# Graph attention, sorted-correlation pooling and a gated expert feed-forward over image tokens

A Trainium2 kernel in raw Bass, and a series of changes to it. Each change is traced through the code, then its result is given.

`prepare` normalises tokens, stores them transposed to `xnt_d`, and stores to `hk_d` the same tokens already combined by the first matrix of a 128-wire sorting network. `pool_rows` handles 64 pairs of 128-token tiles: the tensor engine correlates a pair with all 4096 keys of its image and runs the network as matmuls, while the scalar engine's `ACT.Abs` between ticks turns each sum and difference into what the next matrix needs for a maximum and a minimum. The vector engine merges the sorted groups further, and `pick` gathers chosen ranks into `pooled` for the normalisation, attention table and experts of the previous pair. Two slots `z[0]` and `z[1]` alternate, with `fe_ready` and `fe_copied` counting ticks between tensor and scalar engine. The gpsimd queue of `pool_rows` scatters edges by tile; later blocks take a segment maximum and sum, and combine the expert outputs with the gates.

## The inputs

The reference program's inputs, by name, type and shape:

~~~text
x: float32 [4, 64, 64, 256]
L0_ffn_W_gat: float32 [256, 16]
L0_ffn_att_src: float32 [4, 4]
L0_ffn_att_dst: float32 [4, 4]
L0_ffn_b_gat: float32 [16]
L0_ffn_ln_gamma: float32 [16]
L0_ffn_ln_beta: float32 [16]
L0_ffn_W1: float32 [4, 256, 512]
L0_ffn_b1: float32 [4, 512]
L0_ffn_W2: float32 [4, 512, 256]
L0_ffn_b2: float32 [4, 256]
L0_ffn_edge_index: int32 [2, 1048576]
~~~

## The kernel

This version passes the check below. Parts that the changes do not touch are left out, as marked.

~~~python
import numpy as np
import concourse.bass as bass
from concourse import mybir
F32 = mybir.dt.float32
BF16 = mybir.dt.bfloat16
I32 = mybir.dt.int32
ALU = mybir.AluOpType
ACT = mybir.ActivationFunctionType
AX = mybir.AxisListType
P = 128
IMAGES, SIDE, D = 4, 64, 256
M = SIDE * SIDE
TOKENS = IMAGES * M
TILES = TOKENS // P
PAIRS = TILES // 2
PAIRS_OF_IMAGE = M // P // 2
DC = D // P
BANK = 512
CORR_CHUNKS = M // BANK
EXPERTS, HEADS, HID = 4, 4, 512
HC = HID // P
GAT = HEADS * EXPERTS
TAB = HEADS + GAT + HEADS
LN_C_EPS, LN_T_EPS, LN_G_EPS = 1e-6, 1e-5, 1e-5
EDGES = 1048576
ECOLS = EDGES // P
ECHUNK = 512
EQ = 4
CHUNK = EQ * P
MAX_CHUNKS = EDGES // CHUNK + TILES
CHUNK_COLS = (MAX_CHUNKS + 8 + P - 1) // P
MOST_PAIRS = (MAX_CHUNKS + 3) // 4 * 2
CAPACITY = CHUNK_COLS * P * CHUNK
SENTINEL = 255
BIG = float(2 ** 21)
MASKED = -1.0e30
SUPER = P
GROUPS = SUPER // 4
SCAT = 128
SCAT_SEMS = 8
SUM_SLOTS = 4
C_IDENT, C_RANK, C_ONES, C_IOTA = 0, P, 2 * P, 3 * P
C_DIAG = 4 * P
C_FOLD = C_DIAG + 64
C_CID = C_FOLD + 16
C_WINDOW = C_CID + CHUNK_COLS
C_BEFORE = C_WINDOW + 2 * P - 1
C_PICK = C_BEFORE + 3 * GROUPS
C_LIFT = C_PICK + GROUPS
C_ALL = C_LIFT + 1
C_NET = C_ALL
WIRES = P
HALF = WIRES // 2
UNIT_GROUPS = 4
SLOTS = 2
def group_stages():
    out, p = [], 1
    while p < WIRES:
        out.append((p, 0))
        k = p // 2
        while k >= 1:
            out.append((p, k))
            k //= 2
        p *= 2
    return out
def group_pairs(p, k):
    out = []
    for at in range(0, WIRES, 2 * p):
        if k == 0:
            out += [(at + n, at + 2 * p - 1 - n) for n in range(p)]
        else:
            out += [(c + n, c + k + n) for c in range(at, at + 2 * p, 2 * k) for n in range(k)]
    return out
GROUP_STAGES = group_stages()
TICKS = len(GROUP_STAGES) + 1
BLOCK_TICKS = [t for t, (p, k) in enumerate(GROUP_STAGES) if t > 0 and 2 * p <= HALF]
assert len(BLOCK_TICKS) % 2 == 0
def group_matrices():
    out, wires = [], None
    for p, k in GROUP_STAGES:
        block = HALF if 2 * p <= HALF else WIRES
        rows = [(m // (block // 2) * block + m % (block // 2), pair) for m, pair in enumerate(group_pairs(p, k))]
        if wires is None:
            wires = np.eye(WIRES, dtype=np.float32)
        stage = np.zeros((WIRES, WIRES), np.float32)
        for r, (a, z) in rows:
            stage[:, r] = wires[:, a] + wires[:, z]
            stage[:, r + block // 2] = wires[:, a] - wires[:, z]
        out.append(stage)
        wires = np.zeros((WIRES, WIRES), np.float32)
        for r, (a, z) in rows:
            wires[r, a] = wires[r + block // 2, a] = wires[r, z] = 0.5
            wires[r + block // 2, z] = -0.5
    return out + [wires]
C_TOTAL = C_NET + TICKS * WIRES
def shape_constants():
    c = np.zeros((P, C_TOTAL), np.float32)
    r = np.arange(P)
    c[:, C_IDENT:C_IDENT + P] = np.eye(P)
    c[:, C_RANK:C_RANK + P] = (r[:, None] < r[None, :]) + BIG * np.eye(P)
    c[:, C_ONES:C_ONES + P] = 1.0
    c[:, C_IOTA:C_IOTA + P] = r[None, :]
    c[:, C_DIAG:C_DIAG + 64] = (r[:, None] // 16) == (np.arange(64)[None, :] // 8)
    c[:, C_FOLD:C_FOLD + 16] = (r[:, None] % 16) == np.arange(16)[None, :]
    c[:, C_WINDOW + P - 1] = 1.0
    c[:, C_BEFORE:C_BEFORE + 3 * GROUPS] = r[:, None] < 4 * (np.arange(3 * GROUPS) % GROUPS)[None, :]
    g = r[:3 * GROUPS]
    c[:3 * GROUPS, C_PICK:C_PICK + GROUPS] = (256.0 ** (g // GROUPS))[:, None] * (
        (g % GROUPS)[:, None] == np.arange(GROUPS)[None, :])
    c[:, C_LIFT] = np.where(r % HALF < HALF // 2, 2.0, 0.0)
    c[:, C_NET:] = np.concatenate(group_matrices(), 1)
    c[:, C_CID:C_CID + CHUNK_COLS] = r[:, None] + P * np.arange(CHUNK_COLS)[None, :]
    return c
def sort_stages():
    out, p = [], WIRES
    while p < M:
        k = p
        while k >= 1:
            out.append((p, k))
# ... lines 120 to 122 left out
STAGES = sort_stages()
N_STAGES = len(STAGES)
N_CARRIED = sum(k < p for p, k in STAGES)
# ... lines 126 to 131 left out
def carried_over(buf, p, k):
    m = 2 * p // k
    return buf.rearrange("p (n m k) -> p n m k", m=m, k=k)[:, :, 0::m - 1, :]
# ... lines 135 to 144 left out
RUNS = rank_runs()
# ... lines 146 to 151 left out
    def wait(self):
        self.engine.wait_ge(self.sem, self.base + self.n)
    def then(self, instruction):
        self.mark(instruction)
        self.wait()
class Buffers:
    pass
def build(nc, x, w_gat, att_src, att_dst, b_gat, ln_gamma, ln_beta, w1, b1, w2, b2, edges, consts, out):
    sb = nc.alloc_sbuf_tensor
    sem = nc.alloc_semaphore
    def scratch(name, shape, dt=F32):
        return nc.dram_tensor(name, shape, dt, kind="Internal").ap()
    settled = [sem(f"settled_{e}") for e in ("vector", "gpsimd", "sync", "tensor")]
    xnt_d = scratch("xnt_d", [P, DC, TOKENS])
    hk_d = scratch("hk_d", [P, DC, TOKENS])
    x2_d = scratch("x2_d", [TILES, P, D])
    y_d = scratch("y_d", [TILES, P, EXPERTS * D])
    table_d = scratch("table_d", [TOKENS, TAB])
    words_d = scratch("words_d", [P, ECOLS], I32)
    place_d = scratch("place_d", [P, ECOLS], I32)
    sorted_d = scratch("sorted_d", [CAPACITY, 1], I32)
    chunk_tile_d = scratch("chunk_tile_d", [CHUNK_COLS, P], I32)
# ... lines 174 to 193 left out
    psum = nc.alloc_psum_tensor("psum", [P, 8, BANK], F32)
# ... lines 195 to 233 left out
def prepare(nc, b):
# ... lines 235 to 274 left out
    N_E = ECOLS // ECHUNK // 2
    SUBS = ECHUNK // 64
    N_X = TILES // 8
    with nc.Block() as block:
        @block.sync
        def _(sp):
            sp.dma_start(b.cst[:], b.consts[:, 0:C_ALL]).then_inc(const_in, 16)
            sp.dma_start(b.net[:].rearrange("p t w -> p (t w)"), b.consts[:, C_NET:]).then_inc(const_in, 16)
            for n, v in enumerate((b.att_src.rearrange("h e -> (h e)"), b.att_dst.rearrange("h e -> (h e)"), b.b_gat,
                                   b.ln_gamma, b.ln_beta)):
                sp.dma_start(b.gat[:, n, :], v.rearrange("(o k) -> o k", o=1).broadcast_to([P, GAT])).then_inc(
                    const_in, 16)
            sp.dma_start(b.wtab[:, :, HEADS:HEADS + GAT], b.w_gat.rearrange("(c p) n -> p c n", p=P)).then_inc(
                const_in, 16)
            with sp.Fori(0, N_E) as i:
                for s in range(2):
                    sp.wait_ge(edges_read, (i * 2 + s) if s == 0 else i * 2)
                    col = (i * 2 + s) * ECHUNK
                    sp.dma_start(src_in[:, s, :], edges_v[0, :, bass.ds(col, ECHUNK)]).then_inc(edge_in[s], 16)
                    sp.dma_start(dst_in[:, s, :], edges_v[1, :, bass.ds(col, ECHUNK)]).then_inc(edge_in[s], 16)
            for e in range(EXPERTS):
                sp.dma_start(b.w1s[:, e], b.w1[e].rearrange("(c p) f -> p c f", p=P)).then_inc(weight_in, 16)
                sp.dma_start(b.w2s[:, e], b.w2[e].rearrange("(m p) f -> p m f", p=P)).then_inc(weight_in, 16)
                with nc.allow_non_contiguous_dma("biases by hidden unit"):
                    sp.dma_start(b.b1s[:, e, :], b.b1[e].rearrange("(m p) -> p m", p=P)).then_inc(weight_in, 16)
            sp.dma_start(b.b2s[:], b.b2[:, :]).then_inc(weight_in, 16)
            for s in range(2):
                sp.dma_start(xs[s], x_q[s]).then_inc(x_in[s], 16)
            with sp.Fori(0, N_X) as i:
                for s in range(2):
                    sp.wait_ge(turned_copied, i * 2 + s + 1)
                    tok = (i * 2 + s) * 512
                    sp.dma_start(b.xnt_d[:, :, bass.ds(tok, 512)], xt[s]).then_inc(xt_out[s], 16)
                    sp.dma_start(b.hk_d[:, :, bass.ds(tok, 512)], ht[s]).then_inc(xt_out[s], 16)
                    nxt = ((i * 2 + s + 2) % (TILES // 4))
                    sp.dma_start(xs[s], x_q[bass.ds(nxt, 1)].rearrange("o p q d -> (o p) q d")).then_inc(x_in[s], 16)
            sp.wait_ge(fill_out, 64)
            sp.wait_ge(weight_in, 16 * (3 * EXPERTS + 1))
            for s in range(2):
                sp.wait_ge(xt_out[s], 32 * N_X)
                sp.wait_ge(word_out[s], 16 * N_E)
                sp.wait_ge(x_in[s], 16 * (N_X + 1))
        @block.vector
        def _(dve):
            t = Tally(dve, dve_step)
            nc.vector.memset(b.eps[:, 0:1], LN_C_EPS)
            nc.vector.memset(b.eps[:, 1:2], LN_T_EPS)
            nc.vector.memset(b.eps[:, 2:3], LN_G_EPS)
            nc.vector.memset(fill, SENTINEL).then_inc(fill_ready, 1)
            nc.vector.memset(b.counts[:], 0.0)
            nc.vector.memset(hi_all[:, ECOLS:], 200.0)
            dve.wait_ge(const_in, 16 * 8)
            nc.vector.tensor_copy(b.rank_bf[:], b.cst[:, C_RANK:C_RANK + P])
            nc.vector.tensor_copy(b.ones_bf[:], b.ones)
            nc.vector.tensor_copy(b.order_bf[:], b.cst[:, C_WINDOW:C_ALL])
            nc.vector.tensor_copy(b.iota_bf[:], b.iota).then_inc(consts_cast, 1)
            for c in range(DC):
                for n, at_ in ((0, 0), (1, HEADS + GAT)):
                    t.then(nc.vector.tensor_tensor(tmp[:], b.wtab[:, c, HEADS:HEADS + GAT], b.gat[:, n, :], ALU.mult))
                    t.then(nc.vector.tensor_reduce(b.wtab[:, c, at_:at_ + HEADS],
                                                   tmp[:].rearrange("p (h e) -> p h e", h=HEADS), AX.X, ALU.add))
            base = t.n
            STEPS = 1
            with dve.Fori(0, N_E) as i:
                for s in range(2):
                    k = i * 2 + s
# ... lines 341 to 365 left out
            X_STEPS = 7
# ... lines 367 to 387 left out
        def _(pe):
            pe.wait_ge(consts_cast, 1)
            with pe.Fori(0, 2 * N_E) as k:
                pe.wait_ge(edges_read, k)
                for u in range(SUBS):
                    pe.wait_ge(hot_ready, k * SUBS + u + 1)
                    l16 = hot16[u % 2].rearrange("p j b -> p (j b)")
                    l8 = hot8[u % 2].rearrange("p j b -> p (j b)")
                    for g in range(8):
                        last = nc.tensor.matmul(psum[:, 0, 0:64], l16[:, g * 128:g * 128 + 128],
                                                l8[:, g * 64:g * 64 + 64], start=(u == 0 and g == 0),
                                                stop=(u == SUBS - 1 and g == 7))
                    last.then_inc(hot_used, 1)
            with pe.Fori(0, N_X) as i:
                for s in range(2):
                    k = i * 2 + s
                    pe.wait_ge(normed, k + 1)
                    pe.wait_ge(turned_copied, k)
                    for c in range(DC):
                        for q in range(4):
                            nc.tensor.transpose(psum[:, xt_bank[s][c], q * P:q * P + P],
                                                xn[s][:, q, c * P:c * P + P], b.ident)
                            last = nc.tensor.matmul(psum[:, ht_bank[s][c], q * P:q * P + P],
                                                    xn[s][:, q, c * P:c * P + P], b.net[:, 0, :], start=True,
                                                    stop=True)
                    last.then_inc(turned, 1)
        @block.scalar
        def _(act):
            act.wait_ge(fill_ready, 1)
            fr = b.sorted_d.rearrange("(a p k) o -> a p (k o)", a=4, p=P)
            for a in range(4):
                act.dma_start(fr[a], fill).then_inc(fill_out, 16)
            with act.Fori(0, N_E) as i:
                for s in range(2):
                    k = i * 2 + s
                    act.wait_ge(words_made, k + 1)
                    act.dma_start(b.words_d[:, bass.ds(k * ECHUNK, ECHUNK)], words[:, s, :]).then_inc(word_out[s], 16)
            with act.Fori(0, N_X) as i:
                for s in range(2):
                    k = i * 2 + s
                    act.wait_ge(stats_ready, k + 1)
                    nc.scalar.activation(std[:, s, :], var, ACT.Sqrt).then_inc(std_ready, 1)
                    act.wait_ge(turned, k + 1)
                    act.wait_ge(xt_out[s], i * 32)
                    for c in range(DC):
                        nc.scalar.activation(xt[s][:, c, :], psum[:, xt_bank[s][c], :], ACT.Copy)
                        last = nc.scalar.activation(ht[s][:, c, :], psum[:, ht_bank[s][c], :], ACT.Copy)
                    last.then_inc(turned_copied, 1)
def rank(nc, b):
    sem, carve, psum = b.sem, b.carve, b.psum
    hi_all = carve(0, [ECOLS + SUPER], BF16)
    at = (ECOLS + SUPER) // 2
    places = carve(at, [ECOLS])
    at += ECOLS
    hot = [carve(at, [SUPER, P], BF16),
           b.xnt[:].rearrange("p c m -> p (c m)").bitcast(BF16)[:, 0:SUPER * P].rearrange("p (j c) -> p j c", c=P)]
# ... lines 444 to 475 left out
    SUPERS = ECOLS // SUPER
    with nc.Block() as block:
# ... lines 478 to 537 left out
        def _(pe):
            pe.wait_ge(fold_ready, 1)
            nc.tensor.matmul(psum[:, 0, 0:P], b.ones, spread.rearrange("p a c -> p (a c)"), start=True,
                             stop=True).then_inc(totals_ready, 1)
            pe.wait_ge(base_ready, 1)
            def count(slot, g, bank):
# ... lines 544 to 547 left out
            def bases(k, s):
# ... lines 549 to 551 left out
                nc.tensor.matmul(psum[0:3 * GROUPS, 6, 0:P], b.ones[0:1, 0:3 * GROUPS], carry[0:1, s, :], start=False,
                                 stop=True).then_inc(base_sum_ready, 1)
                nc.tensor.matmul(psum[0:1, 7, 0:P], b.ones_bf[:, 0:1], count_bf, start=True, stop=False)
                nc.tensor.matmul(psum[0:1, 7, 0:P], b.ones[0:1, 0:1], carry[0:1, s, :], start=False,
                                 stop=True).then_inc(carry_sum_ready, 1)
            def ranks(k, s, first):
                bases(k, s)
                pe.wait_ge(digit_step, (k + 1) * 5)
                for g in range(GROUPS):
                    hs = hot[s][:, 4 * g:4 * g + 4, :]
                    out = psum[:, g % 4, :]
                    if not first or g >= 4:
                        pe.wait_ge(rank_used, k * GROUPS + (g - 3) if g >= 3 else k * GROUPS - (3 - g))
                    nc.tensor.matmul(out, pick[:, g:g + 1].broadcast_to([3 * GROUPS, P]),
                                     digits[0:3 * GROUPS, s, :].unsqueeze(1).broadcast_to([3 * GROUPS, 4, P]),
                                     start=True, stop=False)
                    for q in range(3):
                        nc.tensor.matmul(out[:, (q + 1) * P:], b.ones_bf[:],
                                         hs[:, q:q + 1, :].broadcast_to([P, 3 - q, P]), start=False, stop=False)
                    nc.tensor.matmul(out, b.rank_bf[:], hs, start=False, stop=True).then_inc(rank_ready, 1)
                    pe.wait_ge(hot_ready, (k + 1) * GROUPS + (g + 1))
                    last = count(1 - s, g, 4 + (1 - s))
# ... lines 574 to 584 left out
        def _(act):
            with act.Fori(0, SUPERS // 2) as i:
                for s in range(2):
                    k = i * 2 + s
                    act.wait_ge(count_ready, k + 1)
                    act.wait_ge(carry_sum_ready, k)
                    nc.scalar.activation(count_bf, psum[:, 4 + s, 0:P], ACT.Copy).then_inc(count_copied, 1)
                    act.wait_ge(carry_sum_ready, k + 1)
                    nc.scalar.activation(carry[0:1, 1 - s, :], psum[0:1, 7, 0:P], ACT.Copy).then_inc(carry_ready, 1)
        @block.sync
        def _(sp):
            sp.wait_ge(small_made, 1)
            with nc.allow_non_contiguous_dma("a few words"):
                sp.dma_start(b.chunk_tile_d.rearrange("q p -> p q"), tile_i).then_inc(small_out, 16)
            sp.dma_start(b.loops_d[:, :], loops_i[0:1, :]).then_inc(small_out, 16)
            for n in range(4):
                sp.wait_ge(place_made, n + 1)
                sp.dma_start(b.place_d[:, n * quarter:(n + 1) * quarter], place_i[:, n % 2, :]).then_inc(
                    place_out[n % 2], 16)
            sp.wait_ge(small_out, 32)
            for s in range(2):
                sp.wait_ge(place_out[s], 32)
def pool_rows(nc, b):
# ... lines 608 to 648 left out
    PICK_AT, ADD_AT, DEV_AT, NORM_AT = 0, 4, 7, 8
    TURN_AT, TAB_AT, EXPERT_AT = 10, 11, 14
    STEPS = 8
    UNITS = M // WIRES // UNIT_GROUPS
    ROUNDS = UNITS // SLOTS
    PER_PAIR = ROUNDS * TICKS
    LAST_FIRST = (ROUNDS - 1) * TICKS + 1
    FRONT_STEPS = N_STAGES - 2
# ... lines 657 to 659 left out
    with nc.Block() as block:
        @block.sync
        def _(sp):
            def load_rows(i):
                sp.dma_start(rows[:], b.xnt_d[:, :, bass.ds(i * (2 * P), 2 * P)]).then_inc(rows_in, 16)
            def first_stages_done(i):
                for s in range(SLOTS):
                    sp.wait_ge(fe_ready[s], i * PER_PAIR + LAST_FIRST)
            def stores(i):
# ... lines 669 to 678 left out
                sp.dma_start(x2[:], of(x_p, nxt)).then_inc(resid_in, 16)
            sp.dma_start(b.xnt[:], b.hk_d[:, :, 0:M]).then_inc(hk_in, 16)
            load_rows(0)
            sp.dma_start(x2[:], of(x_p, 0)).then_inc(resid_in, 16)
# ... lines 683 to 685 left out
            for image in range(1, IMAGES + 1):
# ... lines 687 to 691 left out
                if image < IMAGES:
                    i = PAIRS_OF_IMAGE * image - 3
                    stores(i)
                    first_stages_done(i + 2)
                    sp.dma_start(b.xnt[:], b.hk_d[:, :, image * M:(image + 1) * M]).then_inc(hk_in, 16)
                    load_rows(i + 3)
            for i in range(PAIRS - 3, PAIRS):
                stores(i)
            sp.wait_ge(resid_in, 16 * (PAIRS + 1))
            sp.wait_ge(x2_out, 16 * PAIRS)
            sp.wait_ge(tab_out, 16 * PAIRS)
            sp.wait_ge(y_out, 16 * PAIRS * EXPERTS)
        @block.tensor
        def _(pe):
            def front(i, j, t):
                if j == 0 and t == 0:
                    pe.wait_ge(hk_in, (i // PAIRS_OF_IMAGE + 1) * 16)
                    pe.wait_ge(rows_in, (i + 1) * 16)
                for s in range(SLOTS):
                    before = j * TICKS + t
                    if not (isinstance(i, int) and i == 0 and before == 0):
                        pe.wait_ge(fe_copied[s], i * PER_PAIR + before)
                        if t in BLOCK_TICKS:
                            pe.sem_inc(b.settled[3], 1)
                    bank = psum[:, 2 * s:2 * s + 2, :]
                    flat = z[s][:].rearrange("p n q -> p (n q)")
                    if t == 0:
                        for n in range(UNIT_GROUPS):
                            key = ((j * SLOTS + s) * UNIT_GROUPS + n) * WIRES
                            for c in range(DC):
                                last = nc.tensor.matmul(bank[:, n // 2, n % 2 * 2 * P:(n % 2 + 1) * 2 * P],
                                                        b.xnt[:, c, key:key + WIRES], rows[:, c, :],
                                                        start=(c == 0), stop=(c == DC - 1))
                    elif t in BLOCK_TICKS:
                        for r in range(2):
                            rr = slice(r * HALF, (r + 1) * HALF)
                            for n in range(2):
                                last = nc.tensor.matmul(psum[n * HALF:(n + 1) * HALF, 2 * s + r, :], b.net[rr, t, rr],
                                                        flat[rr, n * BANK:(n + 1) * BANK], start=True, stop=True)
                    elif t < TICKS - 1:
                        for n in range(2):
                            last = nc.tensor.matmul(bank[:, n, :], b.net[:, t, :], flat[:, n * BANK:(n + 1) * BANK],
                                                    start=True, stop=True)
                    else:
                        for g in range(2):
                            for n in range(UNIT_GROUPS):
                                last = nc.tensor.matmul(bank[:, g, n * WIRES:(n + 1) * WIRES],
                                                        z[s][:, n, g * P:(g + 1) * P], b.net[:, t, :],
                                                        start=True, stop=True)
                    last.then_inc(fe_ready[s], 1)
            def turned(i):
                pe.wait_ge(tn_ready, i + 1)
                for c in range(DC):
                    for g in range(2):
                        last = nc.tensor.transpose(psum[:, 4, (2 * c + g) * P:(2 * c + g + 1) * P],
                                                   tn[:, g, c * P:(c + 1) * P], b.ident)
                last.then_inc(tn_turned, 1)
            def table(i):
# ... lines 750 to 766 left out
            def down(i, e):
# ... lines 768 to 770 left out
                for g in range(2):
# ... lines 772 to 774 left out
                    last = nc.tensor.matmul(psum[:, 6 + g, 0:D], b.ident[0:EXPERTS, e:e + 1].broadcast_to([EXPERTS, P]),
                                            b.b2s[:, :], start=False, stop=True)
                last.then_inc(y_ready, 1)
            def period(i, has_next, has_last):
                for step in range(N_STAGES):
                    if has_last:
                        if step == TURN_AT:
                            turned(i - 1)
                        if step == TAB_AT:
                            table(i - 1)
                        for e in range(EXPERTS):
                            if step == EXPERT_AT + 4 * e:
                                up(i - 1, e)
                            if step == EXPERT_AT + 4 * e + 2:
                                down(i - 1, e)
                    if has_next:
                        for j, t in ticks_of(step):
                            front(i + 1, j, t)
            for j in range(ROUNDS):
                for t in range(TICKS):
                    front(0, j, t)
            period(0, True, False)
            period(1, True, True)
            with pe.Fori(2, PAIRS - 1) as i:
                period(i, True, True)
            period(PAIRS - 1, False, True)
            turned(PAIRS - 1)
            table(PAIRS - 1)
            for e in range(EXPERTS):
                up(PAIRS - 1, e)
                down(PAIRS - 1, e)
        @block.vector
        def _(dve):
            def residual(i):
                dve.wait_ge(picked, i + 1)
                dve.wait_ge(resid_in, (i + 1) * 16)
                t = Tally(dve, dve_step, base=i * STEPS)
# ... lines 812 to 815 left out
                dve.wait_ge(x2_ready, i + 1)
                dve.sem_inc(b.settled[0], 1)
                for g in range(2):
                    last = nc.vector.bn_aggr(mv[:, g, :], stat[:, g, :])
# ... lines 820 to 829 left out
            def sort(i, after_first):
# ... lines 831 to 833 left out
                for s, (p, k) in enumerate(STAGES):
                    for g in range(2):
# ... lines 836 to 844 left out
                        if s == 1 and after_first:
                            dve.wait_ge(picked, i)
                        nc.vector.tensor_tensor(hi_out, hi_in, lo_in, ALU.max)
                        nc.vector.tensor_tensor(lo_out, hi_in, lo_in, ALU.min).then_inc(sorted_[g], 1)
# ... lines 849 to 859 left out
        def _(act):
            def front(i, j, t):
                for s in range(SLOTS):
                    act.wait_ge(fe_ready[s], i * PER_PAIR + (j * TICKS + t + 1))
                    bank = psum[:, 2 * s:2 * s + 2, :]
                    flat = z[s][:].rearrange("p n q -> p (n q)").rearrange("p (n q) -> p n q", n=2)
                    if t == 0:
                        last = nc.scalar.activation(flat, bank, ACT.Abs, bias=b.cst[:, C_LIFT:C_LIFT + 1],
                                                    scale=1.0 / D)
                    elif t < TICKS - 1:
                        last = nc.scalar.activation(flat, bank, ACT.Abs)
                    else:
                        if j == 0 and s == 0 and not (isinstance(i, int) and i == 0):
                            for g in range(2):
                                act.wait_ge(sorted_[g], (i - 1) * N_STAGES + 1)
                        at = (j * SLOTS + s) * UNIT_GROUPS * WIRES
                        last = nc.scalar.activation(fresh_v[:, :, at:at + UNIT_GROUPS * WIRES], bank, ACT.Copy,
                                                    bias=-1.0)
                    last.then_inc(fe_copied[s], 1)
            def pick(i):
                if not (isinstance(i, int) and i == 0):
                    act.wait_ge(tn_turned, i)
                for g in range(2):
                    act.wait_ge(sorted_[g], (i + 1) * N_STAGES)
                    act.wait_ge(carried[g], (i + 1) * N_CARRIED)
                    for first, r, count in RUNS:
                        last = nc.scalar.activation(pooled[:, g, first:first + count],
                                                    done[g][:, r:r + 16 * (count - 1) + 1:16], ACT.Copy)
                last.then_inc(picked, 1)
            def deviation(i):
                act.wait_ge(dve_step, i * STEPS + 3)
                nc.scalar.activation(std[:], var[:], ACT.Sqrt).then_inc(std_ready, 1)
            def turn(i):
                act.wait_ge(tn_turned, i + 1)
                if not (isinstance(i, int) and i == 0):
                    act.wait_ge(y_ready, i * EXPERTS)
                nc.scalar.activation(tt[:].rearrange("p c t -> p (c t)"), psum[:, 4, :], ACT.Copy).then_inc(tt_ready, 1)
            def table(i):
                act.wait_ge(tab_ready, i + 1)
                act.wait_ge(tab_out, i * 16)
                nc.scalar.activation(tab[:].rearrange("p g f -> p (g f)"), psum[:, 5, 0:2 * TAB], ACT.Copy).then_inc(
                    tab_copied, 1)
            def hidden(i, e):
                act.wait_ge(hid_ready, i * EXPERTS + (e + 1))
                if e > 0 or not (isinstance(i, int) and i == 0):
                    act.wait_ge(y_ready, i * EXPERTS + e)
                for m in range(HC):
                    nc.scalar.activation(hid[:, m, :], psum[:, 4 + m // 2, m % 2 * 2 * P:(m % 2 + 1) * 2 * P],
                                         ACT.Gelu, bias=b.b1s[:, e, m:m + 1]).then_inc(gelu_ready, 1)
            def expert_out(i, e):
                act.wait_ge(y_ready, i * EXPERTS + (e + 1))
                if e > 0 or not (isinstance(i, int) and i == 0):
                    act.wait_ge(y_out, (i * EXPERTS + e) * 16)
                nc.scalar.activation(ys[:], psum[:, 6:8, 0:D], ACT.Copy).then_inc(y_copied, 1)
            def carry(i, s, g, n_carried, has_last):
                p, k = STAGES[s]
                act.wait_ge(sorted_[g], i * N_STAGES + s)
                act.wait_ge(carried[g], i * N_CARRIED + n_carried)
                if s == 1 and has_last:
                    act.wait_ge(picked, i)
                nc.scalar.activation(carried_over(half[s % 2][g], p, k), carried_over(half[(s - 1) % 2][g], p, k),
                                     ACT.Copy).then_inc(carried[g], 1)
            def period(i, has_next, has_last):
                n_carried = 0
                for s, (p, k) in enumerate(STAGES):
                    if has_last and s == PICK_AT:
                        pick(i - 1)
                    ticks = ticks_of(s) if has_next else []
                    for g in range(2):
                        if k < p:
                            carry(i, s, g, n_carried, has_last)
                        middle = len(ticks) // 2
                        for j, t in (ticks[middle:] if g else ticks[:middle]):
                            front(i + 1, j, t)
                    n_carried += k < p
                    if has_last:
                        if s == DEV_AT:
                            deviation(i - 1)
                        if s == TURN_AT:
                            turn(i - 1)
                        if s == TAB_AT:
                            table(i - 1)
                        for e in range(EXPERTS):
                            if s == EXPERT_AT + 4 * e + 1:
                                hidden(i - 1, e)
                            if s == EXPERT_AT + 4 * e + 3:
                                expert_out(i - 1, e)
            for j in range(ROUNDS):
                for t in range(TICKS):
                    front(0, j, t)
            period(0, True, False)
            period(1, True, True)
            with act.Fori(2, PAIRS - 1) as i:
                period(i, True, True)
            period(PAIRS - 1, False, True)
            pick(PAIRS - 1)
            deviation(PAIRS - 1)
            turn(PAIRS - 1)
            table(PAIRS - 1)
            for e in range(EXPERTS):
                hidden(PAIRS - 1, e)
                expert_out(PAIRS - 1, e)
        @block.gpsimd
        def _(pool):
            per_sem = SCAT // SCAT_SEMS
            with pool.Fori(0, ECOLS // SCAT // 2) as i:
                for s in range(2):
                    for k in range(SCAT_SEMS):
                        pool.wait_ge(scattered[k], i * (2 * per_sem * 16) + (s * per_sem * 16 if s else 0))
                    pool.sem_inc(b.settled[1], 1)
                    col = (i * 2 + s) * SCAT
                    pool.dma_start(word_s[:, s, :], b.words_d[:, bass.ds(col, SCAT)]).then_inc(pool_in[s], 16)
                    pool.dma_start(place_s[:, s, :], b.place_d[:, bass.ds(col, SCAT)]).then_inc(pool_in[s], 16)
                    pool.wait_ge(pool_in[s], (i + 1) * 32)
                    pool.sem_inc(b.settled[1], 1)
                    for j in range(SCAT):
                        pool.indirect_dma_start(
                            out=b.sorted_d[:, :], out_offset=bass.IndirectOffsetOnAxis(ap=place_s[:, s, j:j + 1], axis=0),
                            in_=word_s[:, s, j:j + 1], in_offset=None, bounds_check=CAPACITY - 1,
                            oob_is_err=False).then_inc(scattered[j % SCAT_SEMS], 16)
            for k in range(SCAT_SEMS):
                pool.wait_ge(scattered[k], ECOLS // SCAT_SEMS * 16)
# ... lines 982 to 987 left out
def segment_max(nc, b):
# ... lines 989 to 1011 left out
    with nc.Block() as block:
        @block.sync
        def _(sp):
            sp.dma_start(tiles_i[0:1, :], b.chunk_tile_d.rearrange("q p -> (q p)").rearrange("(o k) -> o k", o=1)
                         ).then_inc(setup_in, 16)
            sp.dma_start(loops_i[0:1, :], b.loops_d[:, :]).then_inc(setup_in, 16)
            sp.dma_start(table, b.table_d.rearrange("(t p) f -> p t f", p=P)).then_inc(setup_in, 16)
            for s in range(2):
                sp.dma_start(word[s], sorted_c[s]).then_inc(word_in[s], 16)
            sp.wait_ge(setup_in, 48)
            pairs = sp.value_load(loops_i[0:1, 0:1], min_val=1, max_val=MOST_PAIRS)
            with sp.Fori(0, pairs) as i:
                for s in range(2):
                    sp.wait_ge(source_ready, i * 2 + (s + 1))
                    sp.dma_start(word[s], chunk(sorted_c, i * 2 + (s + 2))).then_inc(word_in[s], 16)
                for s in range(2):
                    for q in range(EQ):
                        sp.wait_ge(got_in[s][q], (i + 1) * 16)
                    sp.dma_start(chunk(b.gathered_d, i * 2 + s), got[s].rearrange("p q f -> p (q f)")).then_inc(
                        store_out[s], 16)
            for s in range(2):
                sp.wait_ge(word_in[s], (pairs + 1) * 16)
                sp.sem_inc(b.settled[2], 1)
                sp.wait_ge(store_out[s], pairs * 16)
                sp.sem_inc(b.settled[2], 1)
        @block.vector
# ... lines 1038 to 1074 left out
        def _(pe):
            pe.wait_ge(setup_in, 48)
            pairs = pe.value_load(loops_i[0:1, 0:1], min_val=1, max_val=MOST_PAIRS)
            with pe.Fori(0, pairs) as i:
                for s in range(2):
                    pe.wait_ge(spread_ready, i * 2 + (s + 1))
                    pe.wait_ge(best_ready, i * 4 + (2 * s - 2 if s else 0))
                    for h in range(HEADS):
                        for q in range(EQ):
                            last = nc.tensor.transpose(psum[:, 4 * s + h, q * P:(q + 1) * P], spread[s][:, h, q, :],
                                                       b.ident)
                    last.then_inc(turned, 1)
        @block.gpsimd
        def _(pool):
            pool.wait_ge(setup_in, 48)
            pairs = pool.value_load(loops_i[0:1, 0:1], min_val=1, max_val=MOST_PAIRS)
            with pool.Fori(0, pairs) as i:
                for s in range(2):
                    pool.wait_ge(source_ready, i * 2 + (s + 1))
                    pool.wait_ge(spread_ready, (i * 2 + s) if s == 0 else i * 2)
                    pool.wait_ge(store_out[s], i * 16)
                    pool.sem_inc(b.settled[1], 1)
                    for q in range(EQ):
                        pool.indirect_dma_start(
                            out=got[s][:, q, :], out_offset=None, in_=b.table_d[:, :],
                            in_offset=bass.IndirectOffsetOnAxis(ap=source[s][:, q:q + 1], axis=0),
                            bounds_check=TOKENS - 1, oob_is_err=False).then_inc(got_in[s][q], 16)
def segment_sum(nc, b):
    sem, carve, psum = b.sem, b.carve, b.psum
    W = HEADS + GAT
# ... lines 1105 to 1115 left out
    R = range(SUM_SLOTS)
# ... lines 1117 to 1135 left out
    N = SUM_SLOTS
    MOST = (MAX_CHUNKS + N) // N
# ... lines 1138 to 1141 left out
    with nc.Block() as block:
        @block.sync
        def _(sp):
            sp.dma_start(tiles_i[0:1, :], b.chunk_tile_d.rearrange("q p -> (q p)").rearrange("(o k) -> o k", o=1)
                         ).then_inc(setup_in, 16)
            sp.dma_start(loops_i[0:1, :], b.loops_d[:, :]).then_inc(setup_in, 16)
            sp.wait_ge(setup_in, 32)
            rounds = sp.value_load(loops_i[0:1, 1:2], min_val=1, max_val=MOST)
            with sp.Fori(0, rounds) as i:
                for s in R:
                    sp.wait_ge(value_ready, i * N)
                    sp.dma_start(word[s], chunk(sorted_c, i * N + s)).then_inc(chunk_in[s], 16)
                    sp.dma_start(got[s].rearrange("p q f -> p (q f)"), chunk(b.gathered_d, i * N + s)).then_inc(
                        chunk_in[s], 16)
            for s in R:
                sp.wait_ge(chunk_in[s], rounds * 32)
                sp.sem_inc(b.settled[2], 1)
# ... lines 1159 to 1229 left out
        def _(act):
            act.wait_ge(setup_in, 32)
            rounds = act.value_load(loops_i[0:1, 1:2], min_val=1, max_val=MOST)
            with act.Fori(0, rounds) as i:
                first = i * N
                for s in R:
                    act.wait_ge(turned, first + (s + 1))
                    act.wait_ge(looked_up, first)
                    nc.scalar.activation(hot_t[s].rearrange("p q e -> p (q e)"), psum[:, s, :], ACT.Copy).then_inc(
                        copied, 1)
                for s in R:
                    act.wait_ge(z_step, (first + (s + 1)) * 3)
                    act.wait_ge(summed, first)
                    nc.scalar.activation(value[s][:, :, 0:HEADS], z[s], ACT.Exp).then_inc(exp_ready, 1)
def route(nc, b):
    sem, carve, psum = b.sem, b.carve, b.psum
    W = HEADS + GAT
# ... lines 1247 to 1322 left out
        def _(act):
            act.wait_ge(own_ready, 1)
            nc.scalar.activation(own_w, own, ACT.Exp).then_inc(own_exp, 1)
            act.wait_ge(var_ready, 1)
            nc.scalar.activation(std, var, ACT.Sqrt).then_inc(std_ready, 1)
            act.wait_ge(less_ready, 1)
            nc.scalar.activation(gates, score, ACT.Exp).then_inc(gate_exp, 1)
def combine(nc, b):
    sem, carve = b.sem, b.carve
    Q, SLOTS = 2, 3
# ... lines 1333 to 1340 left out
    ROUNDS = TILES // Q
    LOOPS = ROUNDS // SLOTS
    with nc.Block() as block:
        @block.sync
        def _(sp):
            def load(n, s, before):
                if before is not None:
                    sp.wait_ge(out_done[s], before)
                sp.dma_start(y[s], y_q[bass.ds(n, 1)].rearrange("o p q e d -> (o p) q e d")).then_inc(y_in[s], 16)
                sp.dma_start(acc[s], x_q[bass.ds(n, 1)].rearrange("o p q d -> (o p) q d")).then_inc(y_in[s], 16)
            for s in range(SLOTS):
                load(s, s, None)
            with sp.Fori(1, LOOPS) as i:
                for s in range(SLOTS):
                    load(i * SLOTS + s, s, i * 16)
            for s in range(ROUNDS % SLOTS):
                load(LOOPS * SLOTS + s, s, LOOPS * 16)
            for s in range(SLOTS):
                sp.wait_ge(out_done[s], 16 * (LOOPS + (s < ROUNDS % SLOTS)))
        @block.vector
        def _(dve):
            def gate(n, s, round_):
                dve.wait_ge(y_in[s], (round_ + 1) * 32)
                for e in range(EXPERTS):
                    for q in range(Q):
                        k = n * Q + q
                        last = nc.vector.scalar_tensor_tensor(
                            acc[s][:, q, :], y[s][:, q, e, :],
                            gates[:, bass.ds(k, 1), e:e + 1].rearrange("p o k -> p (o k)"), acc[s][:, q, :],
                            ALU.mult, ALU.add)
                    last.then_inc(gated, 1)
                    dve.wait_ge(gated, n * EXPERTS + (e + 1))
            with dve.Fori(0, LOOPS) as i:
                for s in range(SLOTS):
                    gate(i * SLOTS + s, s, i)
            for s in range(ROUNDS % SLOTS):
                gate(LOOPS * SLOTS + s, s, LOOPS)
        @block.scalar
        def _(act):
            def store(n, s):
                act.wait_ge(gated, (n + 1) * EXPERTS)
                act.dma_start(out_q[bass.ds(n, 1)].rearrange("o p q d -> (o p) q d"), acc[s]).then_inc(
                    out_done[s], 16)
            with act.Fori(0, LOOPS) as i:
                for s in range(SLOTS):
                    store(i * SLOTS + s, s)
            for s in range(ROUNDS % SLOTS):
                store(LOOPS * SLOTS + s, s)
_ORDER = ["x", "L0_ffn_W_gat", "L0_ffn_att_src", "L0_ffn_att_dst", "L0_ffn_b_gat", "L0_ffn_ln_gamma",
          "L0_ffn_ln_beta", "L0_ffn_W1", "L0_ffn_b1", "L0_ffn_W2", "L0_ffn_b2", "L0_ffn_edge_index"]
def program(nc, inputs):
    arrays, args = {}, []
    for name in _ORDER:
        a = np.ascontiguousarray(inputs[name])
        arrays[f"in_{name}"] = a
        args.append(nc.dram_tensor(f"in_{name}", a.shape, mybir.dt.from_np(a.dtype), kind="ExternalInput").ap())
    c = shape_constants()
    arrays["in_constants"] = c
    args.append(nc.dram_tensor("in_constants", c.shape, F32, kind="ExternalInput").ap())
    args.append(nc.dram_tensor("out_0", (IMAGES, SIDE, SIDE, D), F32, kind="ExternalOutput").ap())
# ... lines 1401 to 1410 left out
~~~

## The check

Each version is built for the chip and then run in the instruction-level simulator with its race detector on. The run must end, and the outputs must be finite and agree with the reference within bounds. A version can fail by a data race (a PSUM bank conflict among them), a semaphore race, a deadlock, NaN or inf, wrong values, a read of memory that it has not written, or a refusal by the build. The simulator fills memory that was never written with NaN and refuses most reads of bytes that still belong to an earlier tile.

## Change 1, to the kernel above

~~~diff
--- before.py
+++ after.py
@@ -711,8 +711,6 @@
                     before = j * TICKS + t
                     if not (isinstance(i, int) and i == 0 and before == 0):
                         pe.wait_ge(fe_copied[s], i * PER_PAIR + before)
-                        if t in BLOCK_TICKS:
-                            pe.sem_inc(b.settled[3], 1)
                     bank = psum[:, 2 * s:2 * s + 2, :]
                     flat = z[s][:].rearrange("p n q -> p (n q)")
                     if t == 0:
~~~

The change removes the `pe.sem_inc(b.settled[3], 1)` that followed the `fe_copied[s]` wait in the tensor engine's `front` at ticks in `BLOCK_TICKS`. Two things are to be checked: whether every matmul of a block tick, on both row halves of `flat`, stays ordered after the `fe_copied[s]` wait, and whether nothing else in the kernel depends on the value of `b.settled[3]`.

`BLOCK_TICKS` holds ticks 1 to 20, and `front` skips `pe.wait_ge(fe_copied[s], i * PER_PAIR + before)` only for pair 0 at `before == 0`, so every block tick issues it. The count comes from the scalar engine's `front`: each tick before the last is one activation over all 128 partitions and both halves of `flat`, with `last.then_inc(fe_copied[s], 1)` on it. One count therefore covers rows 0–63 and rows 64–127, and also the reading of banks `2 * s` and `2 * s + 1`.

The four matmuls stand behind that wait in the tensor queue. The Trainium skill, page "TensorE: Matmul & The Clock Gate", says that MATMULs start in program order and only weight loads are pulled ahead; the weights here are `b.net[rr, t, rr]`, which no tick writes. Both row halves stay ordered.

The removed line raised `b.settled[3]` 20 × 2 × 4 = 160 times a pair, after the tensor engine's own wait had passed. Each printed line that names `b.settled` is a `sem_inc`, and the waits of `front` take their thresholds from `fe_copied`, `hk_in` and `rows_in`. The tick order does not rest on `b.settled[3]`.

Verdict: it passes the check.

Result: the version passed the check.

## Change 2, to the kernel above

~~~diff
--- before.py
+++ after.py
@@ -722,12 +722,6 @@
                                 last = nc.tensor.matmul(bank[:, n // 2, n % 2 * 2 * P:(n % 2 + 1) * 2 * P],
                                                         b.xnt[:, c, key:key + WIRES], rows[:, c, :],
                                                         start=(c == 0), stop=(c == DC - 1))
-                    elif t in BLOCK_TICKS:
-                        for r in range(2):
-                            rr = slice(r * HALF, (r + 1) * HALF)
-                            for n in range(2):
-                                last = nc.tensor.matmul(psum[n * HALF:(n + 1) * HALF, 2 * s + r, :], b.net[rr, t, rr],
-                                                        flat[rr, n * BANK:(n + 1) * BANK], start=True, stop=True)
                     elif t < TICKS - 1:
                         for n in range(2):
                             last = nc.tensor.matmul(bank[:, n, :], b.net[:, t, :], flat[:, n * BANK:(n + 1) * BANK],
~~~

The change drops the branch of `front` that ran block ticks as four 64-row matmuls, so those ticks use the full 128-row matmuls. Two things are to be checked: whether `b.net[:, t, :]` is zero outside its two diagonal blocks at every tick in `BLOCK_TICKS`, and whether `psum` and `z[s]` hold the layout that the later ticks expect once the half-and-bank exchange is gone.

At ticks 1 to 20, `2 * p` is at most 64. `group_pairs` walks `at` in steps of `2 * p`, so pairs 0–31 lie on wires 0–63 and pairs 32–63 on wires 64–127. Row `m // 32 * 64 + m % 32`, and the row 32 above it, fall in the same half as pair `m`. The `wires` left by the stage before, also a 64-row stage, links rows only to wires of their own half. Each column of `stage` is therefore zero in the other half, and the 128-row matmul adds only zeros to the 64-row one.

The dropped branch sent row half `r`, column half `n` to partitions of half `n` in bank `2 * s + r`. That exchange undoes itself every second tick, and 20 is even, so tick 21 met the plain layout.

Now `bank[:, n, :]` comes from `flat[:, n * BANK:(n + 1) * BANK]`, and the scalar engine copies bank `n` back to column half `n`. Rows and columns stay put at every block tick. Each bank gets one 512-column matmul with `start=True, stop=True`, and `fe_ready[s]` rides on the second.

Verdict: it passes the check.

Result: the version passed the check.

## Change 3, on top of change 2

~~~diff
--- before.py
+++ after.py
@@ -78,19 +78,20 @@
 def group_matrices():
     out, wires = [], None
     for p, k in GROUP_STAGES:
-        block = HALF if 2 * p <= HALF else WIRES
-        rows = [(m // (block // 2) * block + m % (block // 2), pair) for m, pair in enumerate(group_pairs(p, k))]
+        pairs = group_pairs(p, k)
         if wires is None:
-            wires = np.eye(WIRES, dtype=np.float32)
+            wires = np.zeros((WIRES, WIRES), np.float32)
+            for m, (a, z) in enumerate(pairs):
+                wires[m, a] = wires[HALF + m, z] = 1.0
         stage = np.zeros((WIRES, WIRES), np.float32)
-        for r, (a, z) in rows:
-            stage[:, r] = wires[:, a] + wires[:, z]
-            stage[:, r + block // 2] = wires[:, a] - wires[:, z]
+        for m, (a, z) in enumerate(pairs):
+            stage[:, m] = wires[:, a] + wires[:, z]
+            stage[:, HALF + m] = wires[:, a] - wires[:, z]
         out.append(stage)
         wires = np.zeros((WIRES, WIRES), np.float32)
-        for r, (a, z) in rows:
-            wires[r, a] = wires[r + block // 2, a] = wires[r, z] = 0.5
-            wires[r + block // 2, z] = -0.5
+        for m, (a, z) in enumerate(pairs):
+            wires[m, a] = wires[HALF + m, a] = wires[m, z] = 0.5
+            wires[HALF + m, z] = -0.5
     return out + [wires]
 C_TOTAL = C_NET + TICKS * WIRES
 def shape_constants():
~~~

The change rewrites `group_matrices` so that every stage puts its sums in rows below `HALF` and its differences in the rows above, with a permuted starting `wires`. Two things are to be checked: whether the permuted starting `wires` still leaves a network that sorts each group, and whether the rows where `C_LIFT` holds 2.0 are the rows that hold sums at tick 0.

The first stage is `(1, 0)`, whose pairs are `(2m, 2m + 1)`. The new `wires` sets `wires[m, 2m]` and `wires[64 + m, 2m + 1]` to 1, which is a permutation: token `m` enters wire `2m`, token `64 + m` enters wire `2m + 1`. A sorting network gives the same order from any starting order, and the 0.5 and -0.5 entries read rows `m` and `HALF + m` as the stage wrote them. This place holds.

The sums now sit in rows 0–63 and the differences in rows 64–127. `C_LIFT` is still `np.where(r % HALF < HALF // 2, 2.0, 0.0)`: rows 0–31 and 64–95. Rows 32–63 are sums without a lift, and rows 64–95 are differences with one.

Take correlations `a` and `z` in [-1, 1]. A pair below 32 yields `|a+z+2|` and `|a-z+2|`, which the next matrix reads as `a+2` and `z`, uncompared. A pair from 32 up with -0.2 and -0.4 yields 0.6 and 0.2, read as 0.4 and 0.2 where the lifted values are 0.8 and 0.6. The last tick subtracts 1 from all, so wrong ranks reach `pooled` and the output.

Verdict: it gives wrong values.

Result: the version gave wrong values.

~~~text
output 0 (4, 64, 64, 256): relative error 9.408e-01 (under 2e-2 is asked for); farthest at (3, 33, 48, 54): 0.3899537920951843 for -2.9156110286712646
~~~

## Change 4, on top of change 2

~~~diff
--- before.py
+++ after.py
@@ -73,24 +73,23 @@
     return out
 GROUP_STAGES = group_stages()
 TICKS = len(GROUP_STAGES) + 1
-BLOCK_TICKS = [t for t, (p, k) in enumerate(GROUP_STAGES) if t > 0 and 2 * p <= HALF]
-assert len(BLOCK_TICKS) % 2 == 0
 def group_matrices():
     out, wires = [], None
     for p, k in GROUP_STAGES:
-        block = HALF if 2 * p <= HALF else WIRES
-        rows = [(m // (block // 2) * block + m % (block // 2), pair) for m, pair in enumerate(group_pairs(p, k))]
+        pairs = group_pairs(p, k)
         if wires is None:
-            wires = np.eye(WIRES, dtype=np.float32)
+            wires = np.zeros((WIRES, WIRES), np.float32)
+            for m, (a, z) in enumerate(pairs):
+                wires[m, a] = wires[HALF + m, z] = 1.0
         stage = np.zeros((WIRES, WIRES), np.float32)
-        for r, (a, z) in rows:
-            stage[:, r] = wires[:, a] + wires[:, z]
-            stage[:, r + block // 2] = wires[:, a] - wires[:, z]
+        for m, (a, z) in enumerate(pairs):
+            stage[:, m] = wires[:, a] + wires[:, z]
+            stage[:, HALF + m] = wires[:, a] - wires[:, z]
         out.append(stage)
         wires = np.zeros((WIRES, WIRES), np.float32)
-        for r, (a, z) in rows:
-            wires[r, a] = wires[r + block // 2, a] = wires[r, z] = 0.5
-            wires[r + block // 2, z] = -0.5
+        for m, (a, z) in enumerate(pairs):
+            wires[m, a] = wires[HALF + m, a] = wires[m, z] = 0.5
+            wires[HALF + m, z] = -0.5
     return out + [wires]
 C_TOTAL = C_NET + TICKS * WIRES
 def shape_constants():
@@ -107,7 +106,7 @@
     g = r[:3 * GROUPS]
     c[:3 * GROUPS, C_PICK:C_PICK + GROUPS] = (256.0 ** (g // GROUPS))[:, None] * (
         (g % GROUPS)[:, None] == np.arange(GROUPS)[None, :])
-    c[:, C_LIFT] = np.where(r % HALF < HALF // 2, 2.0, 0.0)
+    c[:HALF, C_LIFT] = 2.0
     c[:, C_NET:] = np.concatenate(group_matrices(), 1)
     c[:, C_CID:C_CID + CHUNK_COLS] = r[:, None] + P * np.arange(CHUNK_COLS)[None, :]
     return c
@@ -161,7 +160,7 @@
     sem = nc.alloc_semaphore
     def scratch(name, shape, dt=F32):
         return nc.dram_tensor(name, shape, dt, kind="Internal").ap()
-    settled = [sem(f"settled_{e}") for e in ("vector", "gpsimd", "sync", "tensor")]
+    settled = [sem(f"settled_{e}") for e in ("vector", "gpsimd", "sync")]
     xnt_d = scratch("xnt_d", [P, DC, TOKENS])
     hk_d = scratch("hk_d", [P, DC, TOKENS])
     x2_d = scratch("x2_d", [TILES, P, D])
@@ -711,8 +710,6 @@
                     before = j * TICKS + t
                     if not (isinstance(i, int) and i == 0 and before == 0):
                         pe.wait_ge(fe_copied[s], i * PER_PAIR + before)
-                        if t in BLOCK_TICKS:
-                            pe.sem_inc(b.settled[3], 1)
                     bank = psum[:, 2 * s:2 * s + 2, :]
                     flat = z[s][:].rearrange("p n q -> p (n q)")
                     if t == 0:
~~~

The change gives `group_matrices` one `HALF`-split row order, sets `C_LIFT` to 2.0 on the first `HALF` rows, and removes `BLOCK_TICKS` and the fourth `settled` semaphore with its increment. Two things are to be checked: whether the `C_LIFT` rows are exactly the sum rows of the first stage, and whether the `fe_copied[s]` wait alone orders the matmuls that read `z[s]`.

The stage `(1, 0)` has 64 pairs `(2m, 2m + 1)`, and the starting `wires` puts token `m` on wire `2m` and token `64 + m` on wire `2m + 1`, a permutation that a sort ignores. Column `m` of the first matrix is token `m` plus token `64 + m`; column `HALF + m` is their difference. So sums fill partitions 0–63 of the tick-0 product, and differences 64–127.

`c[:HALF, C_LIFT] = 2.0` lifts rows 0–63, and `np.zeros` leaves 64–127 at 0. Each sum becomes `a + z + 2`, the sum of two values raised by 1, and each difference is untouched, so `ACT.Abs` and the 0.5 entries give maximum and minimum plus 1. The last tick's `bias=-1.0` takes the 1 away.

Each scalar tick before the last writes all of `flat` in one activation, and every tick raises `fe_copied[s]` once. The matmuls of the next tick follow `pe.wait_ge(fe_copied[s], i * PER_PAIR + before)`, which demands every earlier tick of the slot, 116 a pair. No printed wait involves `settled`, and the list keeps "vector", "gpsimd", "sync" at indices 0, 1 and 2, where the printed `sem_inc` lines name them.

Verdict: it passes the check.

Result: the version passed the check.

## Change 5, on top of change 4

~~~diff
--- before.py
+++ after.py
@@ -160,7 +160,7 @@
     sem = nc.alloc_semaphore
     def scratch(name, shape, dt=F32):
         return nc.dram_tensor(name, shape, dt, kind="Internal").ap()
-    settled = [sem(f"settled_{e}") for e in ("vector", "gpsimd", "sync")]
+    settled = [sem(f"settled_{e}") for e in ("vector", "gpsimd", "sync", "tensor")]
     xnt_d = scratch("xnt_d", [P, DC, TOKENS])
     hk_d = scratch("hk_d", [P, DC, TOKENS])
     x2_d = scratch("x2_d", [TILES, P, D])
@@ -785,8 +785,7 @@
                 for t in range(TICKS):
                     front(0, j, t)
             period(0, True, False)
-            period(1, True, True)
-            with pe.Fori(2, PAIRS - 1) as i:
+            with pe.Fori(1, PAIRS - 1) as i:
                 period(i, True, True)
             period(PAIRS - 1, False, True)
             turned(PAIRS - 1)
@@ -939,8 +938,7 @@
                 for t in range(TICKS):
                     front(0, j, t)
             period(0, True, False)
-            period(1, True, True)
-            with act.Fori(2, PAIRS - 1) as i:
+            with act.Fori(1, PAIRS - 1) as i:
                 period(i, True, True)
             period(PAIRS - 1, False, True)
             pick(PAIRS - 1)
~~~

The change adds a fourth semaphore to `settled` and folds the separate `period(1, True, True)` into the `Fori` loops of the tensor and scalar engines. Two things are to be checked: whether each wait that was skipped for an integer 0 is already satisfied when the first loop pass issues it, and whether the added semaphore leaves the others' allocation and use valid.

The peeled `period(1, True, True)` passed `i - 1` as the integer 0 to `pick`, `turn`, `hidden`, `expert_out` and `down`, and their `isinstance` guards left out waits. In the first loop pass the same argument is a loop expression of value 0, so the waits are issued: `tn_turned` at 0, `y_ready` at `0 * EXPERTS`, `y_ready` again for `e == 0`, `y_out` at 0, and `y_copied` at 0. A semaphore is never below 0, so each passes at once.

`front(i + 1, j, t)` receives 2 in both forms, which its guards never treat as the first pair. On the tensor engine `turned(i - 1)` has no guard and asks for `tn_ready >= 1` either way. `Fori(1, PAIRS - 1)` makes 62 passes, the peeled one plus the former 61, so every increment is still made.

The list `settled` gains "tensor" at its end. Indices 0, 1 and 2 keep vector, gpsimd and sync, which the printed `sem_inc` lines use. The four names are those of the kernel at the head, and the version it starts from removed only this one allocation, so the total returns to that kernel's. The `front` of the version it starts from neither raises nor waits on index 3.

Verdict: it passes the check.

Result: the version passed the check.

## Change 6, on top of change 1

~~~diff
--- before.py
+++ after.py
@@ -107,7 +107,7 @@
     g = r[:3 * GROUPS]
     c[:3 * GROUPS, C_PICK:C_PICK + GROUPS] = (256.0 ** (g // GROUPS))[:, None] * (
         (g % GROUPS)[:, None] == np.arange(GROUPS)[None, :])
-    c[:, C_LIFT] = np.where(r % HALF < HALF // 2, 2.0, 0.0)
+    c[:HALF, C_LIFT] = 2.0
     c[:, C_NET:] = np.concatenate(group_matrices(), 1)
     c[:, C_CID:C_CID + CHUNK_COLS] = r[:, None] + P * np.arange(CHUNK_COLS)[None, :]
     return c
@@ -161,7 +161,7 @@
     sem = nc.alloc_semaphore
     def scratch(name, shape, dt=F32):
         return nc.dram_tensor(name, shape, dt, kind="Internal").ap()
-    settled = [sem(f"settled_{e}") for e in ("vector", "gpsimd", "sync", "tensor")]
+    settled = [sem(f"settled_{e}") for e in ("vector", "gpsimd", "sync")]
     xnt_d = scratch("xnt_d", [P, DC, TOKENS])
     hk_d = scratch("hk_d", [P, DC, TOKENS])
     x2_d = scratch("x2_d", [TILES, P, D])
@@ -792,8 +792,7 @@
                 for t in range(TICKS):
                     front(0, j, t)
             period(0, True, False)
-            period(1, True, True)
-            with pe.Fori(2, PAIRS - 1) as i:
+            with pe.Fori(1, PAIRS - 1) as i:
                 period(i, True, True)
             period(PAIRS - 1, False, True)
             turned(PAIRS - 1)
~~~

The change sets `C_LIFT` to 2.0 on the first `HALF` rows, drops the fourth `settled` semaphore, and folds the tensor engine's `period(1, True, True)` into its `Fori`. Two things are to be checked: whether every wait in the tensor engine's first loop pass can be met, and whether the rows lifted at tick 0 are the rows where `group_matrices` places the sums.

The tensor loop now begins at 1, with `front(i + 1, j, t)` asking for `fe_copied[s] >= 2 * PER_PAIR + before` and `turned(i - 1)` for `tn_ready >= 1`. Those are the thresholds of the peeled call. The scalar engine still runs `period(1, True, True)` and then 61 passes, and makes the same increments in the same order. `front` of the version it starts from no longer touches `b.settled[3]`. This place holds.

`group_matrices` still uses `block = HALF` for the first stage, with `wires` the identity. Pair `m` below 32 puts its sum in row `m` and its difference in row `m + 32`; pairs 32–63 put sums in rows 64–95 and differences in rows 96–127. `c[:HALF, C_LIFT] = 2.0` lifts rows 0–63 instead.

So differences in rows 32–63 gain 2, and tokens `a`, `z` of such a pair come out as `a+2` and `z`, uncompared. Sums in rows 64–95 gain nothing: -0.2 and -0.4 give 0.6 and 0.2 after `ACT.Abs`, read as 0.4 and 0.2 instead of 0.8 and 0.6. The final `bias=-1.0` removes a lift these never had, and `pick` gathers wrong values.

Verdict: it gives wrong values.

Result: the version gave wrong values.

~~~text
output 0 (4, 64, 64, 256): relative error 9.406e-01 (under 2e-2 is asked for); farthest at (3, 33, 48, 54): 0.39277416467666626 for -2.9156110286712646
~~~

## Change 7, on top of change 4

~~~diff
--- before.py
+++ after.py
@@ -785,8 +785,7 @@
                 for t in range(TICKS):
                     front(0, j, t)
             period(0, True, False)
-            period(1, True, True)
-            with pe.Fori(2, PAIRS - 1) as i:
+            with pe.Fori(1, PAIRS - 1) as i:
                 period(i, True, True)
             period(PAIRS - 1, False, True)
             turned(PAIRS - 1)
@@ -906,8 +905,6 @@
                 p, k = STAGES[s]
                 act.wait_ge(sorted_[g], i * N_STAGES + s)
                 act.wait_ge(carried[g], i * N_CARRIED + n_carried)
-                if s == 1 and has_last:
-                    act.wait_ge(picked, i)
                 nc.scalar.activation(carried_over(half[s % 2][g], p, k), carried_over(half[(s - 1) % 2][g], p, k),
                                      ACT.Copy).then_inc(carried[g], 1)
             def period(i, has_next, has_last):
@@ -939,8 +936,7 @@
                 for t in range(TICKS):
                     front(0, j, t)
             period(0, True, False)
-            period(1, True, True)
-            with act.Fori(2, PAIRS - 1) as i:
+            with act.Fori(1, PAIRS - 1) as i:
                 period(i, True, True)
             period(PAIRS - 1, False, True)
             pick(PAIRS - 1)
~~~

The change starts the tensor and scalar `Fori` loops at 1 instead of peeling `period(1, True, True)`, and removes the `picked` wait from `carry` at stage 1. Two things are to be checked: whether the reads of `done[g]` in `pick` are ordered before `carry` overwrites `half[1][g]`, and whether the waits issued in the first loop pass can all be met.

`pick(i - 1)` runs at stage 0 of `period` and reads `done[g]`, which the removed `picked` wait under `s == 1` marks as the buffer that stage 1 writes as `half[1][g]`; its last activation raises `picked`. `carry` at stage 1 keeps two waits. `carried[g] >= i * N_CARRIED` is met by the previous pair's last carry, issued before `pick`. `sorted_[g] >= i * N_STAGES + 1` is met by the vector engine's stage 0, while its own `dve.wait_ge(picked, i)` stands under `s == 1`. Neither covers the reads of `pick`.

In `period(PAIRS - 1, False, True)`, `has_next` is false and `ticks` is empty. No `front` activation, with its wait on `fe_ready`, stands between: `pick(62)` is followed by the stage-1 `carry` for `g == 0`. No wait shows that the activations that read `done[0]` have finished when `carry` writes `half[1][0]`. Here, without a wait or an explicit drain between them, queue order does not show the reads finished. The write races with them.

The first pass's extra waits ask for `tn_turned`, `y_ready`, `y_out` and `y_copied` at 0 and are met at once; that place holds.

Verdict: it fails with a data race.

Result: the version failed with a data race.

~~~text
RaceCondition: Single-core race (core 0)
WRITE(arena) without proper synchronization with prior op READ(arena) which is Activation instruction #24113, but this WRITE is only synchronized with Activation instructions through #24112.
Prior Instruction I-12134 : ACT Activation wait:S[carried0]>=2835 out=[dt.float32@pooled_set:[[512, 128], [1, 10]]] in=[dt.float32@arena_set+8193:[[24576, 128], [16, 10]], 0, 1, 0] func=ActivationFunctionType.Copy 
Current Instruction I-12168 : ACT Activation wait:S[carried0]>=2835 out=[dt.float32@arena_set+8192:[[24576, 128], [256, 16], [192, 2], [1, 64]]] in=[dt.float32@arena_set:[[24576, 128], [256, 16], [192, 2], [1, 64]], 0, 1, 0] func=ActivationFunctionType.Copy  update:S[carried0]++1
~~~
